# A change to a kernel

A Trainium2 kernel in raw Bass. Each change is traced through the code before it is run; then its result is given, and at the end why.

## The inputs

From the reference program:

~~~python
kernel_name = 'mk_gnn_preln_d2_gnn_r8_a7d9f8'
~~~

The reference program's inputs, by name, type and shape:

~~~text
x: float32 [12500, 32]
src: int32 [400000]
dst: int32 [400000]
edge_attr_16: float32 [400000, 16]
edge_weight: float32 [400000]
L0_gnn_W_bond: float32 [16, 1024]
L0_gnn_b_bond: float32 [1024]
L0_gnn_W_ih: float32 [96, 32]
L0_gnn_W_hh: float32 [96, 32]
L0_gnn_b_ih: float32 [96]
L0_gnn_b_hh: float32 [96]
~~~

## The kernel

This version passes the check below. Parts that the changes do not touch are left out, as marked.

~~~python
from contextlib import ExitStack
import concourse.bass as bass
from concourse import mybir
F32 = mybir.dt.float32
BF16 = mybir.dt.bfloat16
I32 = mybir.dt.int32
ALU = mybir.AluOpType
ACT = mybir.ActivationFunctionType
AX = mybir.AxisListType
P = 128
STEPS = 4
CH = 2
NQ = 4
QP = P // NQ
CPT = QP // CH
J1 = 25
JG = 5
J2 = 16
J3 = 16
GI = 2
TU = 4
# ... lines 22 to 27 stand in the diff
K1 = 17
MW = 49
def up(a, b):
    return -(-a // b) * b
class Chain:
    def __init__(self, engine, sem, base=0):
        self.engine, self.sem, self.base, self.n = engine, sem, base, 0
    def __call__(self, instruction):
        instruction.then_inc(self.sem, 1)
        self.n += 1
        self.engine.wait_ge(self.sem, self.base + self.n)
def pairs(engine, total, body):
    with engine.Fori(0, total // 2) as i:
        body(i * 2, 0, i)
        body(i * 2 + 1, 1, i)
    if total % 2:
        body(total - 1, 0, total // 2)
def pairs_after_first(engine, total, body):
    body(0, 0, 0, True)
    if total > 2:
        with engine.Fori(0, (total - 1) // 2) as i:
            body(i * 2 + 1, 1, i, False)
            body(i * 2 + 2, 0, i + 1, False)
    if total % 2 == 0:
        body(total - 1, 1, total // 2 - 1, False)
def gnn_program(nc, x, src, dst, attr, weight, w_bond, b_bond, w_ih, w_hh, b_ih, b_hh, out):
    N, D = x.shape
    E = src.shape[0]
    KA = attr.shape[1]
    assert D == 32 and KA == 16 and E % (P * J1) == 0
    HB = up(N, P) // P
    HG = up(HB, GB)
    NG = HG // GB
    T1 = E // P
    IT1 = T1 // J1
    RUN = J2 // 4
    T2 = up(T1 + RUN * HB, 2 * J2)
    NRUN = T2 // RUN
    IT2 = T2 // J2
    assert IT2 % 2 == 0
    T3 = up(-(-(E + N * (CH - 1)) // P), GI * J3)
    IT3 = T3 // J3
    QS = T3 * QP
    QC = QS // CH
    NCH = NQ * QC
    FULL = N // P
    REST = N - FULL * P
    NT = J3 * CPT
    NGR = IT3 // GI
    GW = GI * NT
    CT = GW // TU
    HT = NT // CT
    USES = ((NGR + 1) // 2, NGR // 2)
    CS = NGR - 2
    KI = up(STEPS * CS * JD, J1) // J1
    assert STEPS * CS * JD >= T1 and KI > IT1
    assert T3 * P < BIG and T2 * P < BIG and HB <= P and HB * D <= 7 * 512 and NGR % 2 == 1 and NRUN % 4 == 0
    assert RB == 2 * GI and GI * HT == TU and CT <= P and GW <= 512
    r3 = nc.dram_tensor("edges_by_node", [T3 * P, W3], F32).ap()
    m2_all = nc.dram_tensor("messages_by_bucket", [T2 * P + RB * P * J3, MW], F32).ap()
    m2 = m2_all[0:T2 * P]
    st = nc.dram_tensor("chunk_sums", [NCH, D], F32).ap()
    ht = nc.dram_tensor("h_table", [HG * P, D], F32).ap()
    gx = nc.dram_tensor("g_by_chunk", [NCH, D], F32).ap()
    gs = nc.dram_tensor("g_of_every_chunk", [NCH, D], F32).ap()
    flags = nc.dram_tensor("carry_flags", [NCH, 1], F32).ap()
    keys_d = nc.dram_tensor("source_keys", [E], F32).ap()
    lo_d_s = nc.dram_tensor("source_low_keys", [E], BF16).ap()
    outer = ExitStack()
    with outer:
# ... lines 98 to 133 left out
        def hold(engine):
            engine.sem_inc(s_seen, 1)
# ... lines 136 to 140 left out
        with ExitStack() as sort:
# ... lines 142 to 418 left out
            s_sc = [sem(f"rows_scattered{b}") for b in range(2)]
# ... lines 420 to 439 left out
            with ExitStack() as c3:
# ... lines 441 to 488 left out
                def _(sp):
                    def low_keys(it, b):
                        sp.wait_ge(s_ot, it * NS + NS)
                        hold(sp)
# ... lines 493 to 498 left out
                    def load(it, b, i):
# ... lines 500 to 502 left out
                        hold(sp)
                        sp.dma_start(key_row[b][:], keys_d[e].unsqueeze(0).broadcast_to([P, EI])).then_inc(s_kr[b], 16)
                        sp.wait_ge(s_row, it + 1)
                        hold(sp)
# ... lines 507 to 522 left out
                def _(pe):
# ... lines 524 to 527 left out
                    def body(it, b, i, first):
                        for s in range(NS):
# ... lines 530 to 536 left out
                            else:
                                pe.wait_ge(s_bxr, t)
                                was = at - S if s or b else 2 * J1 - S
                                hold(pe)
# ... lines 541 to 548 left out
                            for k, (j0, j1) in enumerate(BATCHES):
                                pe.wait_ge(s_nf, t * NB3 + k + 1)
                                hold(pe)
# ... lines 552 to 555 left out
                                if k == 0:
                                    pe.wait_ge(s_lr, t + 1)
                                    hold(pe)
# ... lines 559 to 564 left out
                def _(act):
# ... lines 566 to 587 left out
                    def make_row(it, b, i):
                        act.wait_ge(s_ld[b], i * 48 + 48)
                        act.wait_ge(s_sc[b], i * (16 * J1))
# ... lines 591 to 608 left out
                def _(dve):
# ... lines 610 to 664 left out
                    def place_m2_b(ch, b):
                        pos = row[b][:, :, W_POS_D].bitcast(I32)
                        ch(dve.tensor_scalar(pos, si[:], P - 1, L2, ALU.bitwise_and, ALU.logical_shift_left))
                        ch(dve.tensor_tensor(ti[:], ti[:], pos, ALU.bitwise_or))
                        ch(dve.tensor_scalar(si[:], si[:], 7 + L2, 7 + L2, ALU.logical_shift_right, ALU.logical_shift_left))
                        dve.tensor_tensor(pos, si[:], ti[:], ALU.bitwise_or).then_inc(s_place, 1)
                    stages = (place_r3_a, place_r3_b, place_r3_c, place_m2_a, place_m2_b)
                    def place_stage(n, ch, it, b, i):
                        if n == 0:
                            dve.wait_ge(s_lk, it * NS + NS)
                            dve.wait_ge(s_bp, it * NS + NS)
                            dve.wait_ge(s_rp, it * NS + 3 * NS)
                            dve.wait_ge(s_sc[b], i * (16 * J1))
                            dve.wait_ge(s_place, it + 2)
                        stages[n](ch, b)
                    take_keys(0, 0)
                    for n in (1, 2, 3):
                        builds[n](0, 0)
                    def body(it, b, i, first):
                        ch = Chain(dve, s_v3, (it - 1) * KP + base) if not first else None
                        by_tile = key_row[b][:].rearrange("l (u p) -> l u p", u=J1)
                        for s in range(NS):
                            t = it * NS + s
                            tiles = slice(s * S, (s + 1) * S)
                            dve.wait_ge(s_bx, t + 1)
                            if s == 0:
                                dve.wait_ge(s_obd, it + 1)
                            dve.wait_ge(s_bp, t)
                            dve.tensor_tensor(prod_b[:], bank(nextb), o_bd[:, b * J1 + s * S:b * J1 + s * S + S, :], ALU.mult).then_inc(s_bxr, 1)
                            if s == 0:
                                dve.wait_ge(s_kr[b], i * 16 + 16)
                                dve.wait_ge(s_kf, it + 1)
                            dve.wait_ge(s_rp, t + 2 * NS)
                            for j0, j1 in BATCHES:
                                for j in range(j0, j1):
                                    u, m = s * S + j, j - j0 + 1
                                    last = dve.scalar_tensor_tensor(out=junk[j][:, 0:m, :], in0=by_tile[:, u - m + 1:u + 1, :], scalar=key_f[b][:, u:u + 1],
                                                                    in1=pcon[:, 3 - m:3, :], op0=ALU.is_equal, op1=ALU.mult,
                                                                    accum_out=rep_[b][:, u:u + 1])
                            last.then_inc(s_rp, 1)
                            dve.wait_ge(s_bxr, t + 1)
                            dve.tensor_reduce(bpos[b][:, tiles], prod_b[:], AX.X, ALU.add).then_inc(s_bp, 1)
                            if s < len(builds):
                                builds[s](it + 1, 1 - b)
                            dve.wait_ge(s_look, t + 1)
                            if s == 0:
                                dve.wait_ge(s_oh, it * 2 + 2)
                            dve.wait_ge(s_lk, t)
                            dve.tensor_tensor(prod_l[:], bank(plook[(b + s) % 2]), o_hi[b][:, tiles, :], ALU.mult).then_inc(s_lr, 1)
                            if not first:
                                place_stage(s, ch, it - 1, 1 - b, i + b - 1)
                            dve.wait_ge(s_lr, t + 3)
                            dve.tensor_reduce(look[b][:, tiles], prod_l[:], AX.X, ALU.add).then_inc(s_lk, 1)
                        assert first or ch.n == KP, ch.n
                    pairs_after_first(dve, IT1, body)
                    last = IT1 - 1
                    ch = Chain(dve, s_v3, last * KP + base)
                    for n in range(len(stages)):
                        place_stage(n, ch, last, last % 2, last // 2)
                @block.gpsimd
                def _(pool):
                    def clear_flags(columns):
                        for h in columns:
                            pool.indirect_dma_start(
                                out=flags, out_offset=bass.IndirectOffsetOnAxis(ap=flag_at[:, h:h + 1], axis=0),
                                in_=zrow[:], in_offset=None, bounds_check=NCH - 1, oob_is_err=False).then_inc(s_flag, 16)
                    clear_flags(range(HB // 2))
                    def scatter(it, b, i):
                        pool.wait_ge(s_row, it + 3)
# ... lines 734 to 739 stand in the diff
                    pairs(pool, IT1, scatter)
                    pool.wait_ge(s_sc[0], 16 * J1 * ((IT1 + 1) // 2))
                    pool.wait_ge(s_sc[1], 16 * J1 * (IT1 // 2))
        lay = ExitStack()
        with lay:
            sb, _ = alloc(lay)
            cat = sb("agg_h_one", [P, HG, 2 * D + 2])
            wb = sb("w_bond_blocks", [P, K1, P])
            wx = sb("w_gru", [2 * D + 2, 4 * D])
            mask4 = sb("chunk_of_row", [P, CPT])
            mean = sb("mean", [P, HG])
            var = sb("var", [P, HG])
            dis = sb("deg_inv_sqrt", [P, HG])
            s_x = sem("x_loaded")
            s_xz = sem("x_cleared")
            s_w = sem("weights_loaded")
            s_wz = sem("weights_cleared")
            s_sq = sem("sqrt_wanted")
            s_sqd = sem("sqrt_done")
            s_h0 = sem("h0_stored")
            s_ln = [0]
            def norm_relu(dve, ch, xin, xout, tmp, c=slice(0, HG)):
                wide = [P, c.stop - c.start, D]
                m, v = mean[:, c], var[:, c]
                ch(dve.tensor_reduce(m, xin, AX.X, ALU.add))
                ch(dve.tensor_scalar(m, m, 1.0 / D, None, ALU.mult))
                ch(dve.tensor_tensor(tmp, xin, m.unsqueeze(2).broadcast_to(wide), ALU.subtract))
                ch(dve.tensor_tensor(xout, tmp, tmp, ALU.mult))
                ch(dve.tensor_reduce(v, xout, AX.X, ALU.add))
                ch(dve.tensor_scalar(v, v, 1.0 / D, EPS, ALU.mult, ALU.add))
                dve.sem_inc(s_sq, 1)
                s_ln[0] += 1
                dve.wait_ge(s_sqd, s_ln[0])
                ch(dve.reciprocal(m, v))
                ch(dve.tensor_tensor(tmp, tmp, m.unsqueeze(2).broadcast_to(wide), ALU.mult))
                ch(dve.tensor_scalar(xout, tmp, 0.0, None, ALU.max))
            def node_rows(table, rows):
                return table[0:rows].rearrange("(h l) d -> l h d", l=P)
            with ExitStack() as c6:
                sb, pb = alloc(c6)
                wl = sb("w_bond_rows", [P, K1, D])
                wlt = sb("w_bond_cols", [P, K1, D])
                wg = sb("w_gru_rows", [2 * D, 3, D])
                wgt = sb("w_gru_cols", [2 * D, 3, D])
                xs = sb("x_nodes", [P, HG, D])
                tmp = sb("ln_tmp", [P, HG, D])
                pn = sb("pn", [P, 1])
                pni = sb("pni", [P, 1], I32)
                block = c6.enter_context(nc.Block())
                @block.sync
                def _(sp):
                    sp.wait_ge(s_xz, 1)
                    n = 1
                    sp.dma_start(xs[:, 0:FULL, :], node_rows(x, FULL * P)).then_inc(s_x, 16)
                    if REST:
                        sp.dma_start(xs[0:REST, FULL, :], x[FULL * P:N, :]).then_inc(s_x, 16)
                        n = 2
                    sp.wait_ge(s_wz, 1)
                    for q in range(NQ):
                        rows = wl[q * D:(q + 1) * D]
                        sp.dma_start(rows[:, 0:KA, :], w_bond.rearrange("k (i j) -> i k j", j=D)).then_inc(s_w, 16)
                        sp.dma_start(rows[:, KA, :], b_bond.rearrange("(i j) -> i j", j=D)).then_inc(s_w, 16)
                    sp.dma_start(wg[0:D], w_ih.rearrange("(b g) j -> g b j", g=D)).then_inc(s_w, 16)
                    sp.dma_start(wg[D:2 * D], w_hh.rearrange("(b g) j -> g b j", g=D)).then_inc(s_w, 16)
                    sp.dma_start(wx[2 * D:2 * D + 1, 0:3 * D], b_ih.rearrange("(a g) -> a g", a=1)).then_inc(s_w, 16)
                    sp.dma_start(wx[2 * D + 1:2 * D + 2, 0:2 * D], b_hh[0:2 * D].rearrange("(a g) -> a g", a=1)).then_inc(s_w, 16)
                    sp.dma_start(wx[2 * D + 1:2 * D + 2, 3 * D:4 * D], b_hh[2 * D:3 * D].rearrange("(a g) -> a g", a=1)).then_inc(s_w, 16)
                    sp.wait_ge(s_xz, 2)
                    sp.dma_start(node_rows(ht, HG * P), cat[:, :, D:2 * D]).then_inc(s_h0, 16)
                    sp.wait_ge(s_h0, 16)
                @block.gpsimd
                def _(pool):
                    for h in range(HB // 2, HB):
                        pool.indirect_dma_start(
                            out=flags, out_offset=bass.IndirectOffsetOnAxis(ap=flag_at[:, h:h + 1], axis=0),
                            in_=zrow[:], in_offset=None, bounds_check=NCH - 1, oob_is_err=False).then_inc(s_flag, 16)
                    pool.wait_ge(s_flag, 16 * HB)
                @block.scalar
                def _(act):
                    act.wait_ge(s_sq, 1)
                    act.sqrt(var[:], var[:]).then_inc(s_sqd, 1)
                @block.vector
                def _(dve):
                    ch = Chain(dve, s_cv, steps_v[0])
                    ch(dve.memset(xs[:, FULL:HG, :], 0.0)) if FULL < HG else None
                    dve.sem_inc(s_xz, 1)
                    ch(dve.memset(wx[:], 0.0))
                    dve.sem_inc(s_wz, 1)
                    ch(dve.memset(wb[:], 0.0))
                    ch(dve.memset(cat[:], 1.0))
                    ch(dve.tensor_copy(pni[:], part_f[:]))
                    ch(dve.tensor_scalar(pni[:], pni[:], QP - 1, CH.bit_length() - 1, ALU.bitwise_and, ALU.logical_shift_right))
                    ch(dve.tensor_copy(pn[:], pni[:]))
                    ch(dve.tensor_scalar(mask4[:], iota1_f[:, 0:CPT], -1.0, pn[:, 0:1], ALU.add, ALU.is_equal))
                    dve.wait_ge(s_x, 16 * (2 if REST else 1))
                    norm_relu(dve, ch, xs[:], cat[:, :, D:2 * D], tmp[:])
                    dve.sem_inc(s_xz, 1)
                    dve.wait_ge(s_w, 16 * (2 * NQ + 5))
                    ch(dve.transpose(wlt[:].rearrange("p k j -> p (k j)"), wl[:].rearrange("p k j -> p (k j)")))
                    for q in range(NQ):
                        a = q * D
                        ch(dve.tensor_copy(wb[a:a + D, :, a:a + D], wlt[a:a + D]))
                    ch(dve.transpose(wgt[:].rearrange("p k j -> p (k j)"), wg[:].rearrange("p k j -> p (k j)")))
                    ch(dve.tensor_copy(wx[0:D, 0:3 * D], wgt[0:D].rearrange("p k j -> p (k j)")))
                    ch(dve.tensor_copy(wx[D:2 * D, 0:2 * D], wgt[D:2 * D, 0:2].rearrange("p k j -> p (k j)")))
                    ch(dve.tensor_copy(wx[D:2 * D, 3 * D:4 * D], wgt[D:2 * D, 2]))
                    steps_v[0] += ch.n
            s_rec = [sem(f"rec3_loaded{j}") for j in range(RB)]
            s_hg = [sem(f"h_gathered{j}") for j in range(RB)]
            s_fl = [sem(f"carry_flags_loaded{b}") for b in range(2)]
            s_a = sem("a_made")
            s_hb = sem("h_spread")
            s_t = sem("outer_in_psum")
            s_ts = sem("outer_copied")
            s_msg = sem("messages")
            s_scan = sem("scanned")
            s_tr = sem("scan_transposed")
            s_sc = sem("scan_copied")
            s_st = [sem(f"scan_stored{b}") for b in range(2)]
            s_cr = sem("carries_loaded")
            s_g = [sem(f"sums_gathered{g}") for g in range(NG)]
            s_agg = sem("aggregated")
            s_catt = sem("cat_transposed")
            s_ct = sem("cat_t_copied")
            s_gate = sem("gates_in_psum")
            s_sig = sem("sigmoid_done")
            s_pre = sem("pre_tanh")
            s_tanh = sem("tanh_done")
            s_new = sem("h_new")
            s_hw = sem("h_stored")
            s_v6 = sem("step_chain")
            s_do = sem("dst_onehots_of_group")
            s_dc = sem("dst_of_group_counted")
            s_dd = sem("degrees_added")
            s_dk = sem("dst_keys_in_psum")
            rows3 = r3.rearrange("(i p u) w -> i p (u w)", p=P, u=J3)
            st_rows = st.rearrange("(q i c) d -> i c q d", q=NQ, c=CT)
            flag_rows = flags.rearrange("(q g c) w -> g (w q) c", q=NQ, c=GW)
            GPB = 2
            NB = J3 // GPB
            RING = 2
            HALF = J3 // 2
            LATER = HALF + 2
            KC = K1 * CPT
            with ExitStack() as c7:
                sb, pb = alloc(c7)
                rec = [sb(f"rec3_{j}", [P, J3, W3]) for j in range(RB)]
                hb = [sb(f"h_rows{j}", [P, J3, D]) for j in range(RB)]
                hq = [sb(f"h_by_quarter{b}", [P, J3, NQ, D]) for b in range(2)]
                am = [sb(f"a_masked{b}", [P, J3, K1, CPT]) for b in range(2)]
                ts = [sb(f"outer_sums{b}", [P, K1, GW]) for b in range(2)]
                fl = [sb(f"carry_flags{b}", [P, GW]) for b in range(2)]
                sc = [sb(f"scan{b}", [P, GW]) for b in range(2)]
                sct = [sb(f"scan_t{b}", [P, TU, P]) for b in range(2)]
                cr = sb("carries", [P, NQ - 1, D])
                tail = hq[0][:].rearrange("p u q d -> p (u q d)")
                ends = [0]
                for width in (GB * D, GB * P, GB * 2 * D, GB * D, GB * D):
                    ends.append(ends[-1] + width)
                assert ends[-1] <= J3 * NQ * D
                crt, ct, rz, tn, tw = [tail[:, a:z].rearrange("p (h d) -> p h d", h=GB) for a, z in zip(ends, ends[1:])]
                ct = ct[0:2 * D + 2]
                sums = ts[0][:].rearrange("p k c -> p (k c)")[:, 0:HG * D].rearrange("p (h d) -> p h d", d=D)
                pt = [pb(f"outer{k}", [P, GPB, 512]) for k in range(RING)]
                pm = pb("msg_psum", [P, 512])
                px = pb("scan_t_psum", [P, TU, P])
                pg = pb("gates", [P, 8, P])
                mask_ps = pg[:, GB, 0:CPT]
                quarter_ps = pg[:, GB, CPT:CPT + NQ]
                dst_ps = pg[:, GB, CPT + NQ:CPT + NQ + 2 * JD]
                o_dl = sb("dst_low_onehots", [P, JD, P], BF16)
                o_dh = sb("dst_bucket_onehots", [P, JD, HB], BF16)
                lo_all = lo_d[:].rearrange("p i u -> p (i u)")
                hi_all = hi_d[:].rearrange("p i u -> p (i u)")
                block = c7.enter_context(nc.Block())
                def nsteps(eng, body):
                    with eng.Fori(0, STEPS) as s:
                        body(s)
                def groups_of_step(eng, s, body):
                    body(s * IT3, s * NGR, 0, 0, 0, 0)
                    body(s * IT3 + GI, s * NGR + 1, 1, 0, 1, 1)
                    with eng.Fori(1, NGR // 2) as i:
                        body(s * IT3 + i * (2 * GI), s * NGR + i * 2, 0, i, i * 2, 2)
                        body(s * IT3 + i * (2 * GI) + GI, s * NGR + i * 2 + 1, 1, i, i * 2 + 1, 2)
                    body(s * IT3 + (NGR - 1) * GI, s * NGR + NGR - 1, 0, NGR // 2, NGR - 1, 2)
                @block.sync
                def _(sp):
                    def step(s):
                        def group(n0, ng, b, i, g, past):
                            for j in range(GI):
                                sp.wait_ge(s_a, n0 + j + 1)
                                sp.wait_ge(s_hb, n0 + j + 1)
                                sp.dma_start(rec[b * GI + j][:], rows3[bass.ds(g * GI + j, 1)].rearrange("a p w -> (a p) w")).then_inc(s_rec[b * GI + j], 16)
                            sp.wait_ge(s_scan, ng + 1)
                            sp.dma_start(fl[b][:], flag_rows[bass.ds(g, 1)].rearrange("a q c -> (a q) c")
                                         .unsqueeze(1).broadcast_to([NQ, QP, GW])).then_inc(s_fl[b], 16)
                        groups_of_step(sp, s, group)
                        for b in range(2):
                            sp.wait_ge(s_st[b], s * (16 * TU * USES[b]) + 16 * TU * USES[b])
                        for q in range(NQ - 1):
                            sp.dma_start(cr[:, q, :], st[QC * (q + 1) - 1:QC * (q + 1), :].broadcast_to([P, D])).then_inc(s_cr, 16)
                        for g in range(NG):
                            sp.wait_ge(s_new, s * NG + g + 1)
                            sp.dma_start(ht[g * GB * P:(g + 1) * GB * P].rearrange("(h l) d -> l h d", l=P),
                                         cat[:, g * GB:(g + 1) * GB, D:2 * D]).then_inc(s_hw, 16)
                        sp.wait_ge(s_hw, s * (16 * NG) + 16 * NG)
                        hold(sp)
                    nsteps(sp, step)
                @block.gpsimd
                def _(pool):
                    def step(s):
                        pool.wait_ge(s_hw, s * (16 * NG))
                        hold(pool)
                        def group(n0, ng, b, i, g, past):
                            for j in range(GI):
                                r = b * GI + j
                                pool.wait_ge(s_rec[r], (s * USES[b] + i) * 16 + 16)
                                pool.wait_ge(s_hb, n0 + j + 1)
                                hold(pool)
                                for u in range(J3):
# ... lines 960 to 965 stand in the diff
                                    ).then_inc(s_hg[r], 16)
                        groups_of_step(pool, s, group)
                        for b in range(2):
                            pool.wait_ge(s_st[b], s * (16 * TU * USES[b]) + 16 * TU * USES[b])
                        hold(pool)
                        for g in range(NG):
                            for h in range(g * GB, (g + 1) * GB):
                                pool.indirect_dma_start(
                                    out=sums[:, h, :], out_offset=None, in_=st,
                                    in_offset=bass.IndirectOffsetOnAxis(ap=last_chunk[:, h:h + 1], axis=0)).then_inc(s_g[g], 16)
                    nsteps(pool, step)
                @block.vector
                def _(dve):
                    K = 2 * (NQ - 1) * NG + 3 * NG
                    V0 = 5 + NQ
                    dve.memset(sc[1][:], 0.0).then_inc(s_v6, 1)
                    dve.tensor_copy(mask_ps, mask4[:]).then_inc(s_v6, 1)
                    dve.memset(quarter_ps, 0.0).then_inc(s_v6, 1)
                    dve.memset(node_d[:], 0.0).then_inc(s_v6, 1)
                    dve.wait_ge(s_v6, 4)
                    for q in range(NQ):
                        dve.memset(pg[q * QP:(q + 1) * QP, GB, CPT + q:CPT + q + 1], 1.0).then_inc(s_v6, 1)
                    dve.wait_ge(s_v6, V0 - 1)
                    dve.sem_inc(s_do, 1)
                    dve.sem_inc(s_dd, 1)
                    dve.sem_inc(s_a, RB)
                    dve.sem_inc(s_hb, RB)
                    dve.sem_inc(s_scan, 2)
                    def step(s):
                        def make_a(n, b, i, j):
                            r = b * GI + j
                            dve.wait_ge(s_rec[r], (s * USES[b] + i) * 16 + 16)
                            dve.wait_ge(s_t, n * NB + NB)
                            dve.tensor_tensor(am[j][:], rec[r][:, :, 0:K1].unsqueeze(3).broadcast_to([P, J3, K1, CPT]),
                                              mask_ps.unsqueeze(1).unsqueeze(1).broadcast_to([P, J3, K1, CPT]),
                                              ALU.mult).then_inc(s_a, 1)
                        def spread_h(n, b, i, j):
                            r = b * GI + j
                            dve.wait_ge(s_hg[r], (s * USES[b] + i) * (16 * J3) + 16 * J3)
                            dve.wait_ge(s_t, n * NB + NB)
                            dve.tensor_tensor(hq[j][:], hb[r][:].unsqueeze(2).broadcast_to([P, J3, NQ, D]),
                                              quarter_ps.unsqueeze(1).unsqueeze(3).broadcast_to([P, J3, NQ, D]),
                                              ALU.mult).then_inc(s_hb, 1)
                        def scan(ng, b, uses):
                            dve.wait_ge(s_msg, ng + 3)
                            dve.wait_ge(s_fl[b], uses * 16 + 16)
                            dve.wait_ge(s_scan, ng + 2)
                            dve.wait_ge(s_tr, ng + 1)
                            dve.tensor_tensor_scan(sc[b][:], fl[b][:], pm[:, 0:GW],
                                                   sc[1 - b][:, GW - 1:GW], ALU.mult, ALU.add).then_inc(s_scan, 1)
                        def take_dst(g):
                            tiles = bass.ds(s * (CS * JD) + (g - 2) * JD, JD)
                            dve.wait_ge(s_do, s * CS + g - 1)
                            dve.tensor_copy(dst_ps[:, 0:JD], lo_all[:, tiles])
                            dve.tensor_copy(dst_ps[:, JD:2 * JD], hi_all[:, tiles]).then_inc(s_dk, 1)
                        def onehots_of_dst(g):
                            dve.wait_ge(s_dk, s * CS + g - 1)
                            dve.wait_ge(s_dc, s * CS + g - 1)
                            dve.tensor_tensor(o_dl[:], iota_b[:].unsqueeze(1).broadcast_to([P, JD, P]),
                                              dst_ps[:, 0:JD].unsqueeze(2).broadcast_to([P, JD, P]), ALU.is_equal)
                            dve.tensor_tensor(o_dh[:], iota_b[:, 0:HB].unsqueeze(1).broadcast_to([P, JD, HB]),
                                              dst_ps[:, JD:2 * JD].unsqueeze(2).broadcast_to([P, JD, HB]), ALU.is_equal).then_inc(s_do, 1)
                        def add_degrees(g):
                            dve.wait_ge(s_dc, s * CS + g)
                            dve.wait_ge(s_dd, s * CS + g - 1)
                            dve.tensor_tensor(node_d[:, 0:HB], node_d[:, 0:HB], px[:, 0, 0:HB], ALU.add).then_inc(s_dd, 1)
                        def group(n0, ng, b, i, g, past, last=False):
                            if past == 2:
                                scan(ng - 2, b, s * USES[b] + i - 1)
                                take_dst(g)
                            spread_h(n0, b, i, 0)
                            make_a(n0 + 1, b, i, 1)
                            if past == 2:
                                onehots_of_dst(g)
                                add_degrees(g)
                            spread_h(n0 + 1, b, i, 1)
                            if b == 0 and not last:
                                make_a(n0 + GI, 1, i, 0)
# ... lines 1044 to 1052 left out
                        scan(s * NGR + NGR - 2, 1, s * USES[1] + USES[1] - 1)
                        scan(s * NGR + NGR - 1, 0, s * USES[0] + USES[0] - 1)
# ... lines 1055 to 1092 left out
                def _(pe):
                    pe.sem_inc(s_dc, 1)
                    pe.sem_inc(s_t, 2 * NB)
                    pe.sem_inc(s_msg, 2)
                    pe.sem_inc(s_tr, 2)
                    def step(s):
# ... lines 1099 to 1106 left out
                        def count_dst(ng, g_):
                            pe.wait_ge(s_do, s * CS + g_)
                            pe.wait_ge(s_sc, ng + 1)
                            hold(pe)
# ... lines 1111 to 1113 left out
                        def turn_scan(ng, b):
                            pe.wait_ge(s_scan, ng + 3)
                            pe.wait_ge(s_sc, ng + 1)
                            hold(pe)
# ... lines 1118 to 1120 left out
                        def group(n0, ng, b, i, g_, past):
                            for j in range(GI):
                                pe.wait_ge(s_a, n0 + (j + RB + 1))
                                pe.wait_ge(s_hb, n0 + (j + RB + 1))
                                for g in range(NB):
                                    if g == NB // 2 and j == 1 and past == 2:
                                        pe.wait_ge(s_dd, s * CS + g_)
                                        turn_scan(ng - 2, b)
                                    if g == NB - 2 and j == 0 and past == 2:
                                        count_dst(ng - 2, g_)
                                    pe.wait_ge(s_ts, n0 * NB + (j * NB + g + 1))
                                    for u in range(GPB):
                                        last = pe.matmul(pt[g % RING][:, u, 0:KC], hq[j][:, g * GPB + u, :, :].rearrange("p q d -> p (q d)"),
                                                         am[j][:, g * GPB + u, :, :].rearrange("p k c -> p (k c)"), start=True, stop=True)
                                    last.then_inc(s_t, 1)
                                    if past:
                                        k = j * NB + g
                                        weigh(ng - 1, 1 - b, n0 * NB + RING, k, k + 1 if k < GI * NB - 1 else K1)
                        groups_of_step(pe, s, group)
                        turn_scan(s * NGR + NGR - 2, 1)
                        weigh(s * NGR + NGR - 1, 0, s * (IT3 * NB) + IT3 * NB + RING, 0, K1)
# ... lines 1142 to 1156 left out
                def _(act):
                    act.sem_inc(s_ts, RING)
                    act.sem_inc(s_sc, 1)
                    def step(s):
                        def store(ng, b, uses, g_):
                            act.wait_ge(s_tr, ng + 3)
                            act.wait_ge(s_st[b], uses * (16 * TU))
                            act.copy(sct[b][0:CT], px[0:CT]).then_inc(s_sc, 1)
                            act.wait_ge(s_sc, ng + 2)
# ... lines 1166 to 1168 left out
                        def group(n0, ng, b, i, g_, past):
                            act.wait_ge(s_msg, ng + 1)
                            for j in range(GI):
                                for g in range(NB):
                                    act.wait_ge(s_t, n0 * NB + (j * NB + g + 1 + 2 * NB))
                                    w = GPB * CPT
# ... lines 1175 to 1178 left out
                            if past == 2:
                                store(ng - 2, b, s * USES[b] + i - 1, g_ - 2)
                        groups_of_step(act, s, group)
                        store(s * NGR + NGR - 2, 1, s * USES[1] + USES[1] - 1, NGR - 2)
                        store(s * NGR + NGR - 1, 0, s * USES[0] + USES[0] - 1, NGR - 1)
# ... lines 1184 to 1211 left out
            s_ms = [sem(f"messages_scattered{r}") for r in range(RB)]
# ... lines 1213 to 1222 left out
            with ExitStack() as c8:
# ... lines 1224 to 1283 left out
                def _(dve):
# ... lines 1285 to 1325 left out
                    def rows(g, b, i):
                        for j in range(GI):
# ... lines 1328 to 1330 left out
                            dve.wait_ge(s_ms[r], i * (16 * J3))
# ... lines 1332 to 1339 left out
                                              ALU.mult).then_inc(s_mm, 1)
                            dve.wait_ge(s_mm, n * MP + (MP * RB + 4))
                            dve.tensor_tensor(ix[r][:], ix[r][:], fx[r][:], ALU.add).then_inc(s_mm, 1)
                            dve.wait_ge(s_q1, n + 1)
                            dve.tensor_tensor(prest[j % 2][:], pmsg[j % 2][:], part_of[r][:, :, 0:D], ALU.subtract).then_inc(s_mm, 1)
                            dve.wait_ge(s_q2, n + 1)
                            dve.wait_ge(s_mm, n * MP + (MP * RB + 7))
                            dve.tensor_tensor(part_of[r][:, :, 2 * D:3 * D], prest[j % 2][:], part_of[r][:, :, D:2 * D],
                                              ALU.subtract).then_inc(s_mm, 1)
                    message_groups(dve, spread, rows)
                @block.scalar
                def _(act):
                    act.wait_ge(s_sq, 2)
                    act.sqrt(var[:], var[:]).then_inc(s_sqd, 1)
                    for k in range(NSEG):
                        c = slice(k * SEG, k * SEG + SEG)
                        act.wait_ge(s_sq, 3 + k)
                        act.sqrt(var[:, c], var[:, c]).then_inc(s_sqd, 1)
                    act.sem_inc(s_gc, 1)
                    def spread(g, b, i):
                        act.wait_ge(s_gtb, g + 3)
                        act.wait_ge(s_gst[b], i * (16 * TU))
                        act.copy(gc[b][0:CT], pgb[0:CT]).then_inc(s_gc, 1)
                        act.wait_ge(s_gc, g + 2)
                        for t in range(TU):
                            act.dma_start(gs_rows[bass.ds(g * GI + t // HT, 1), t % HT].rearrange("a k q d -> (a k) q d"),
                                          gc[b][0:CT, t, :].rearrange("c (q d) -> c q d", d=D)).then_inc(s_gst[b], 16)
                    def parts_of_rows(g, b, i):
                        for j in range(GI):
                            n = g * GI + j
                            act.wait_ge(s_mm, n * MP + (MP * RB + 5))
                            act.copy(part_of[b * GI + j][:, :, 0:D], pmsg[j % 2][:]).then_inc(s_q1, 1)
                            act.wait_ge(s_mm, n * MP + (MP * RB + 7))
                            act.copy(part_of[b * GI + j][:, :, D:2 * D], prest[j % 2][:]).then_inc(s_q2, 1)
                    message_groups(act, spread, parts_of_rows)
                    for b in range(2):
                        act.wait_ge(s_gst[b], 16 * TU * USES[b])
                @block.tensor
                def _(pe):
                    pe.wait_ge(s_sv, 1)
                    pe.matmul(pgb[:, 0, 0:1], sv[:].rearrange("p q d -> p (q d)"), ones_f[:, 0:1], start=True, stop=True).then_inc(s_ini, 1)
                    pe.sem_inc(s_gt, 2)
                    pe.sem_inc(s_gtb, 2)
                    def spread(g, b, i):
                        pe.wait_ge(s_gl[b], i * (16 * TU) + 16 * TU)
                        pe.wait_ge(s_gsc, g + 2)
                        hold(pe)
                        for t in range(TU):
                            last = pe.transpose(pgt[:, t * CT:(t + 1) * CT], gl[b][0:CT, t, :], ident_f[0:CT, 0:CT])
                        last.then_inc(s_gt, 1)
                        pe.wait_ge(s_gpm, g + 1)
                        pe.wait_ge(s_gc, g + 1)
                        hold(pe)
                        for t in range(TU):
                            last = pe.transpose(pgb[0:CT, t, :], gpm[:, t // HT, (t % HT) * CT:(t % HT + 1) * CT], ident_f[:])
                        last.then_inc(s_gtb, 1)
                    message_groups(pe, spread, lambda g, b, i: None)
                @block.gpsimd
                def _(pool):
                    for h in range(HB):
                        if h % SEG == 0:
                            pool.wait_ge(s_g7, h // SEG + 1)
                        pool.indirect_dma_start(
                            out=gx, out_offset=bass.IndirectOffsetOnAxis(ap=flag_at[:, h:h + 1], axis=0),
                            in_=sums[:, h, :], in_offset=None, bounds_check=NCH - 1, oob_is_err=False).then_inc(s_gs, 16)
                    def rows(g, b, i):
                        for j in range(GI):
                            r = b * GI + j
# ... lines 1408 to 1413 stand in the diff
                    message_groups(pool, lambda g, b, i: None, rows)
                    for r in range(RB):
                        pool.wait_ge(s_ms[r], 16 * J3 * USES[r // GI])
            s_ldn = [sem(f"messages_loaded{b}") for b in range(4)]
            s_on = sem("onehots_n")
            s_sum = sem("messages_summed")
            s_acc0 = sem("sums_cleared")
            s_z8 = sem("zeros_8")
            s_y = sem("y_made")
            s_out = sem("out_stored")
            rows8 = m2.rearrange("(i p u) w -> i p (u w)", p=P, u=J2)
            with ExitStack() as c9:
                sb, pb = alloc(c9)
                mr = [sb(f"mr{b}", [P, J2, MW]) for b in range(4)]
                rows_b = [m[:].bitcast(BF16) for m in mr]
                assert IT2 % 4 == 0
                def quads(engine, body):
                    with engine.Fori(0, IT2 // 4) as i:
                        for b in range(4):
                            body(i * 4 + b, b, i)
                on = [sb(f"on{b}", [P, J2, P], BF16) for b in range(2)]
                zero = sb("zero8", [P, 512])
                y = sb("y", [P, HB, D])
                acc = pb("node_sums", [P, 7 * 512])
                block = c9.enter_context(nc.Block())
                @block.sync
                def _(sp):
                    def load(it, b, i):
                        sp.wait_ge(s_sum, it + 1)
                        hold(sp)
                        sp.dma_start(mr[b][:], rows8[bass.ds(it, 1)].rearrange("a p w -> (a p) w")).then_inc(s_ldn[b], 16)
                    quads(sp, load)
                    sp.wait_ge(s_y, 1)
                    n = 0
                    if FULL:
                        sp.dma_start(node_rows(out, FULL * P), y[:, 0:FULL, :]).then_inc(s_out, 16)
                        n += 16
                    if REST:
                        sp.dma_start(out[FULL * P:N, :], y[0:REST, FULL, :]).then_inc(s_out, 16)
                        n += 16
                    sp.wait_ge(s_out, n)
                @block.vector
                def _(dve):
                    dve.memset(zero[:], 0.0).then_inc(s_z8, 1)
                    def build(it, b, i):
                        dve.wait_ge(s_ldn[b], i * 16 + 16)
                        dve.wait_ge(s_sum, it + 3)
                        by_two = [P, J2, P // 2, 2]
                        dve.tensor_tensor(on[b % 2][:].rearrange("p n (w k) -> p n w k", k=2),
                                          iota1_b[:].rearrange("p (w k) -> p w k", k=2).unsqueeze(1).broadcast_to(by_two),
                                          rows_b[b][:, :, 3 * D:3 * D + 2].unsqueeze(2).broadcast_to(by_two), ALU.is_equal).then_inc(s_on, 1)
                    quads(dve, build)
                    dve.wait_ge(s_sum, IT2 + 4)
                    ch = Chain(dve, s_cv, steps_v[0])
                    ch(dve.tensor_tensor(y[:], acc[:, 0:HB * D].rearrange("p (h d) -> p h d", d=D),
                                         dis[:, 0:HB].unsqueeze(2).broadcast_to([P, HB, D]), ALU.mult))
                    dve.tensor_tensor(y[:], y[:], xs[:, 0:HB, :], ALU.add).then_inc(s_y, 1)
                @block.tensor
                def _(pe):
                    pe.sem_inc(s_sum, 4)
                    pe.wait_ge(s_z8, 1)
                    for k in range(7):
                        pe.matmul(acc[:, 512 * k:512 * k + 512], zero[:, 0:P], zero[:], start=True, stop=False, skip_group_check=True)
                    def body(it, b, i):
                        regs = hi_registers(pe, pack_d, it)
                        pe.wait_ge(s_on, it + 1)
                        hold(pe)
                        for u in range(J2):
                            for k in range(3):
# ... lines 1483 to 1504 left out
~~~

## The check

Each version is built for the chip and then run in the instruction-level simulator with its race detector on. The run must end, and the outputs must be finite and agree with the reference within bounds. A version can fail by a data race, a semaphore race, a deadlock, NaN or inf, wrong values, a read of memory that it has not written, or a refusal by the build. The simulator fills memory that was never written with NaN and refuses most reads of bytes that still belong to an earlier tile.

## Change 1, to the kernel above

~~~diff
--- before.py
+++ after.py
@@ -22,6 +22,7 @@
 RB = 4
 GB = 7
 JD = 8
+IN_AIR = 4
 BIG = 1 << 23
 EPS = 1e-5
 W_ONE, W_DST, W_WEIGHT, W_POS_D, W_LO_D, W3 = 16, 17, 18, 19, 20, 21
@@ -734,6 +735,8 @@
                         pool.wait_ge(s_place, it + 3)
                         hold(pool)
                         for u in range(J1):
+                            if u >= IN_AIR and u % 2 == 0:
+                                pool.wait_ge(s_sc[b], i * (16 * J1) + 16 * (u - IN_AIR + 1))
                             pool.indirect_dma_start(
                                 out=r3, out_offset=bass.IndirectOffsetOnAxis(ap=place[b][:, u:u + 1], axis=0),
                                 in_=row[b][:, u, :], in_offset=None).then_inc(s_sc[b], 16)
@@ -960,6 +963,11 @@
                                     if u in (0, LATER) and past:
                                         pool.wait_ge(s_t, n0 * NB + (j * NB + NB + (HALF // GPB if u else 0)))
                                         hold(pool)
+                                    if u == 2 and (j or past):
+                                        other = b * GI if j else (1 - b) * GI + GI - 1
+                                        pool.wait_ge(s_hg[other], (s * USES[b if j else 1 - b] + i) * (16 * J3) + (16 * J3 if j or b else 0))
+                                    if u >= IN_AIR and u % 2 == 0:
+                                        pool.wait_ge(s_hg[r], (s * USES[b] + i) * (16 * J3) + 16 * (u - IN_AIR + 1))
                                     pool.indirect_dma_start(
                                         out=hb[r][:, u, :], out_offset=None, in_=ht,
                                         in_offset=bass.IndirectOffsetOnAxis(ap=rec[r][:, u, W_DST:W_DST + 1].bitcast(I32), axis=0)
@@ -1408,6 +1416,8 @@
                             pool.wait_ge(s_mm, (g * GI + j) * MP + (MP * RB + MP))
                             hold(pool)
                             for u in range(J3):
+                                if u >= IN_AIR and u % 2 == 0:
+                                    pool.wait_ge(s_ms[r], i * (16 * J3) + 16 * (u - IN_AIR + 1))
                                 pool.indirect_dma_start(
                                     out=m2_all, out_offset=bass.IndirectOffsetOnAxis(ap=ix[r][:, u:u + 1], axis=0),
                                     in_=ms[r][:, u, :], in_offset=None).then_inc(s_ms[r], 16)
~~~

### Trace

1. The diff, hunk by hunk.
- Hunk 1 adds the constant `IN_AIR = 4`.
- Hunk 2, pool's `scatter`: before the indirect DMA into `r3` for even `u >= 4`, a wait on `s_sc[b]` (J1 = 25).
- Hunk 3, pool's gather from `ht` into `hb[r]`: a wait on `s_hg[other]` at `u == 2`, and a wait on `s_hg[r]` at even `u >= 4` (J3 = 16).
- Hunk 4, the scatter into `m2_all`: a wait on `s_ms[r]` at even `u >= 4`.
No buffer, bank, shape or increment changes.

2. Can hunk 2 hang? For i = 0, u = 4 the target is 16*(4-4+1) = 16, and DMAs 0..3 are already issued, giving up to 64. At u = 24 the target is 16*21 = 336, with 24 issued (384). For a middle trip i = 3, u = 12: 1200 + 144 = 1344, against 1200 + 192 issued. Every target is below what pool has already issued, so there is no hang. The odd last tile uses `i = total // 2`, the count of earlier uses of b = 0, so the base is right.

3. Is the base settled when a trip begins? `place_stage` has `dve.wait_ge(s_sc[b], i * (16 * J1))` ahead of the placement, and pool waits for `s_place` at it + 3 afterwards. All 25 earlier DMAs of that slot are therefore complete. Only the current trip's DMAs can supply the part above the base.

4. Which increments meet the wait at u = 4? Four DMAs are in flight, each with `.then_inc(s_sc[b], 16)`, and the wait asks for one 16. DMA 0 may supply it, or DMA 1, 2 or 3, or a mixture of single +1 steps from several. The Trainium skill's DMA page says DMAs through the same engine are not ordered in their writes, and that two DMAs in flight sharing one semaphore let a wait pass before the earlier one has fully landed. At u = 6 the target is 48 with six issued. The u = 4 wait proved only a sum of 16, so it pins down no particular DMA. Nothing printed makes pool's DMAs finish one by one. This is a wait that different increments can meet.

5. Does any data depend on that wait? The destinations are rows of `r3`, and `row[b]` is released by the full `i * (16 * J1)` waits, with the final waits on both semaphores at the end. The added wait only throttles. No byte is read on its strength, so neither a data race nor wrong values follow; the ambiguity lies in the semaphore itself.

6. Hunk 3, `u == 2`. Group b = 0, j = 0, past = 2: `other` = 1*2 + 1 = 3, target (s*USES[1] + i)*256 + 0, exactly all i completed uses of slot 3 in this step. Group b = 1, j = 0: `other` = 1, target (s*USES[0] + i)*256 + 256, the use just issued. For j = 1: `other` = b*GI, same use, +256. The first group with j = 0 has past = 0 and skips it. In the last group b = 0, i = NGR//2 = USES[1], so the target is (s+1)*USES[1]*256, all issued. These are full totals of 16 DMAs with none beyond issued on that semaphore, so they are unambiguous and cannot hang.

7. Hunk 3, `u >= 4`. Earlier uses of slot r are complete: `spread_h` waits for `+ 16 * J3` and pool waits for `s_hb` at n0 + j + 1. At u = 4 the target is base + 16 with four gathers issued; at u = 14 it is base + 176 with 14 issued. The shape is that of step 4, so the ambiguity repeats. The readers of `hb[r]` still need the full 256, so the data is safe. At u = 10 = LATER the `s_t` wait comes first; the new wait needs only DMAs already issued.

8. Hunk 4. Dve waits `s_ms[r]` at `i * (16 * J3)` before reusing the slot, then pool waits `s_mm`. Within the trip, u = 4 waits for base + 16 with four scatters in flight: a third site with the same fault. `ms` and `ix` stay protected by full counts.

9. Are the printed waits otherwise partial? `s_kr[b]`, `s_rec[r]`, `s_hg[r]`, `s_ms[r]`, `s_flag`, `s_h0`, `s_x` and `s_w` are each waited on at the full sum of what is issued. So the old lines do not show that a partial sum is tolerated. Space, operands and dtypes are untouched.

10. Weighing: no hang, no data dependence on the new sums, values unchanged. The fault met first would be the `s_sc[b]` wait at u = 4 of the first scatter, where any of four unordered DMAs can meet the count. The remaining doubt is whether the detector treats DMAs from one pool queue as ordered. The forecast is a semaphore race.

Verdict before the run: it fails with a semaphore race (chance of passing: 24 in 100).

### Result

The version failed with a semaphore race.

~~~text
SemaphoreRace: Pool (I-2545) waits for semaphore $126 rows_scattered0 >= 16, which can be met by Pool (I-2529) (incremented it to 16) and also by Pool (I-2538) (incremented it to 64): on hardware the wait may pass after either.
~~~

## Trying a fix

Step 4 found it: I-2545 is the `rows_scattered0 >= 16` wait at `u = 4`, I-2529 and I-2538 (16 and 64) two of its four unordered scatters. Steps 7 and 8 name its twins. Each throttle must count everything issued; draining every `IN_AIR` DMAs does, without new semaphores.

~~~diff
--- before.py
+++ after.py
@@ -736,6 +736,6 @@
                         hold(pool)
                         for u in range(J1):
-                            if u >= IN_AIR and u % 2 == 0:
-                                pool.wait_ge(s_sc[b], i * (16 * J1) + 16 * (u - IN_AIR + 1))
+                            if u and u % IN_AIR == 0:
+                                pool.wait_ge(s_sc[b], i * (16 * J1) + 16 * u)
                             pool.indirect_dma_start(
                                 out=r3, out_offset=bass.IndirectOffsetOnAxis(ap=place[b][:, u:u + 1], axis=0),
@@ -967,6 +967,6 @@
                                         other = b * GI if j else (1 - b) * GI + GI - 1
                                         pool.wait_ge(s_hg[other], (s * USES[b if j else 1 - b] + i) * (16 * J3) + (16 * J3 if j or b else 0))
-                                    if u >= IN_AIR and u % 2 == 0:
-                                        pool.wait_ge(s_hg[r], (s * USES[b] + i) * (16 * J3) + 16 * (u - IN_AIR + 1))
+                                    if u and u % IN_AIR == 0:
+                                        pool.wait_ge(s_hg[r], (s * USES[b] + i) * (16 * J3) + 16 * u)
                                     pool.indirect_dma_start(
                                         out=hb[r][:, u, :], out_offset=None, in_=ht,
@@ -1417,6 +1417,6 @@
                             hold(pool)
                             for u in range(J3):
-                                if u >= IN_AIR and u % 2 == 0:
-                                    pool.wait_ge(s_ms[r], i * (16 * J3) + 16 * (u - IN_AIR + 1))
+                                if u and u % IN_AIR == 0:
+                                    pool.wait_ge(s_ms[r], i * (16 * J3) + 16 * u)
                                 pool.indirect_dma_start(
                                     out=m2_all, out_offset=bass.IndirectOffsetOnAxis(ap=ix[r][:, u:u + 1], axis=0),
~~~

Before DMA `u`, exactly `u` DMAs of the trip are issued, so base plus `16 * u` is met only when all have landed; later increments follow the wait in pool's program order. The last targets, base + 384 for `J1 = 25` and base + 192 for `J3 = 16`, are already issued, so no hang arises. The `u == 2` waits are full totals too. A second fault hidden behind the first stop remains possible but unlikely. Chance of passing: 91 in 100.

The patched version passed the check.

The pass confirms step 4's cause, and the patch cures the fault; no hunk was tested alone and the patched version was not run on a chip. It gives up the sliding window: a trip drains completely at each multiple of `IN_AIR`. The limit stays per slot: four gathers left over plus two new ones can be in flight before the `u == 2` wait, and neither scatter loop has such a cross-slot wait.

## Why change 1 failed

The deciding rule is that an increment which a wait does not count is safe when it is ordered after the wait or after the increments that the wait did count. Of the scatters already in flight, those not counted were ordered after neither. Before the change `row[b]` was guarded by waits for full sums, and it still is: the new wait guards no bytes. On a chip only the intended limit on DMAs in flight would become loose (not run).

The trace in hindsight. The forecast was right, and step 4 decided it. The recounts of steps 2, 6 and 7 hold: 336 against 384 at u = 24, 1344 against 1392 at i = 3, 176 at u = 14, and the full totals. Step 3 takes the order of `s_place` partly on trust, since its starting value is in left-out lines; step 8 likewise rests on the unprinted `message_groups`. Step 7 concludes rightly, but its `s_hb` wait reaches four tiles back, while slots 0 and 1 were last used two tiles before the first group of a later step; there pool's waits on `s_st` and `s_hw` between the steps cover the earlier use, partly through left-out lines. The result settles the doubt of step 10 for this wait: the increments that these DMAs from one Pool queue make on one semaphore are not taken as ordered. The message did not reach the sites of steps 7 and 8; the patched version changes all three waits together, so its pass does not show separately that those two would have failed.

To carry over. When a wait is put on a semaphore that several DMAs in flight increment, compare its target with the sum of all increments issued so far. Where the target is smaller, each increment that it leaves out must be ordered after the wait or after the increments that it counts; being issued from one Pool queue is not such an order.
